# A change to a kernel

A Trainium2 kernel in raw Bass. Each change is traced through the code before it is run; then its result is given, and at the end why.

## The inputs

From the reference program:

~~~python
kernel_name = 'mk_gnn_resnorm_d4_gnn_r64_0a89d3'
~~~

The reference program's inputs, by name, type and shape:

~~~text
x: float32 [100000, 48]
src: int32 [25000]
dst: int32 [25000]
edge_attr_40: float32 [25000, 40]
edge_attr_48: float32 [25000, 48]
edge_weight: float32 [25000]
node_type_119: int32 [100000]
node_vec: float32 [100000]
L0_gnn_eps: float32 [1]
L1_gnn_W: float32 [48, 48]
L1_gnn_b: float32 [48]
L2_gnn_W: float32 [48, 48]
L2_gnn_b: float32 [48]
L3_gnn_W1: float32 [48, 40]
L3_gnn_b1: float32 [48]
L3_gnn_W2: float32 [48, 48]
L3_gnn_b2: float32 [48]
L3_gnn_emb: float32 [119, 32]
L3_gnn_adaptW: float32 [32, 32]
L3_gnn_gamma: float32 [48]
L3_gnn_beta: float32 [48]
~~~

## The kernel

This version passes the check below. Parts that the changes do not touch are left out, as marked.

~~~python
from contextlib import ExitStack, contextmanager
import concourse.bass as bass
from concourse import mybir
P = 128
D = 48
N = 100000
CN = 784
NP = P * CN
E = 25000
CE = 196
EP = P * CE
R = 28
H = 14
NBLK = CE // R
DBLK = CN // R
PER = DBLK // NBLK
XW = 52
YW = D + 1
RW = 99
DIS, PLACE = D + 49, D + 50
A_DIM = 40
EW = 91
Z = 120
G = 32
EPS = 1e-5
SORT_C = 256
REC_PAIRS, SRC_PAIRS, LAST_PAIRS = 6, (2, 3, 4, 5), 4
SORT_P = EP // SORT_C
GROUPS = -(-CE // 8)
EARLY = {10: 0, 11: 1, 12: 2, 13: 3}
MESSAGES = {24 * (c - 3) // 10: c for c in range(4, 14)}
SKIP = float(1 << 20)
HALF_NODES = NP // 2
UP, DOWN = 256 - HALF_NODES, 65536 + 256 + HALF_NODES - 1
F32 = mybir.dt.float32
I32 = mybir.dt.int32
I16 = mybir.dt.int16
BF16 = mybir.dt.bfloat16
class Count:
    def __init__(self, sem, step=1):
        self.sem, self.step, self.n, self.turn = sem, step, 0, 0
    def add(self):
        self.n += self.step
        return self.step
    def up(self, times=1):
        self.n += self.step * times
        return self.now()
    def now(self):
        return self.turn + self.n
def sort_turns():
    now, turns = 0, []
    for m in range(1, 16):
        if m > 8:
            turns.append(now)
            now = (now + 1 + m - 8) % 2
            turns.append(now)
            now = (now + 1) % 2
        now = (now + min(m, 8)) % 2
    return turns, now
@contextmanager
def loop(eng, times, per):
    with eng.Fori(0, times) as i:
        before = {c: c.n for c in per}
        for c, k in per.items():
            c.turn = i * (k * c.step)
        yield i
        for c, k in per.items():
            assert c.n - before[c] == k * c.step, (c.sem, c.n - before[c], k * c.step)
            c.turn = 0
    for c, k in per.items():
        c.n = before[c] + times * k * c.step
def bass_gnn(nc, A, OUT):
    ALU, ACT, X = mybir.AluOpType, mybir.ActivationFunctionType, mybir.AxisListType.X
    ctx = ExitStack()
    with ctx:
        def sb(name, shape, dt=F32):
            return ctx.enter_context(nc.sbuf_tensor(name, shape, dt))
        def ps(name):
            return ctx.enter_context(nc.psum_tensor(name, [P, 512], F32))
        def sem(name):
            return ctx.enter_context(nc.semaphore(name))
        def dram(name, shape, dt=F32):
            return nc.dram_tensor(name, shape, dt, kind="Internal").ap()
        XA = dram("xa_table", [NP, XW])
# ... lines 85 to 87 left out
        REC = dram("edge_records", [EP, RW])
        RECB = dram("records_by_src", [EP, RW])
        H2 = dram("h2_by_src", [EP, D])
        SRC_D = dram("src_by_dst", [EP + 2], I32)
        DST_D = dram("dst_by_dst", [EP + 2], I32)
        EW_D = dram("ew_by_dst", [EP])
        EA48_D = dram("ea48_by_dst", [EP, D])
        EA40_D = dram("ea40_by_dst", [A_DIM, CE, P])
        ZT = dram("types_of_src", [CE, P], BF16)
        SRT = dram("sorted_src", [P * SORT_C + 2], I32)
        def blk(table, k, w=D):
            return table.rearrange("(p c) d -> p c d", p=P)[:, bass.ds(k * R, R), 0:w]
        MG = sb("MG", [P, 1 + CE, D])
        M = MG[:, 1:1 + CE, :]
        XD = sb("XD", [P, CE, XW])
        XS = XD[:, :, 0:D]
        GX = sb("GX", [P, CE, RW - D])
# ... lines 105 to 114 left out
        w1c = sb("w1c", [98, 96])
# ... lines 116 to 128 left out
        end = sb("end", [P, CE])
# ... lines 130 to 138 left out
        ident = sb("ident", [P, P])
# ... lines 140 to 189 left out
        va, vb = (doflat[:, 1100 + k * SORT_C:1100 + (k + 1) * SORT_C] for k in range(2))
        pos2 = doflat[:, 1100 + 2 * SORT_C:1100 + 3 * SORT_C].bitcast(I32)
# ... lines 192 to 202 left out
        psT = [ps("psT0"), ps("psT1")]
# ... lines 204 to 210 left out
        ROWS = tuple(f"rows{c}" for c in range(CE // H))
        S = {n: sem(n) for n in (
# ... lines 213 to 216 left out
            "hot", "lane_ready", "lane_hot", "counted", "deg_done", "col_ready", "xa_ld0", "xa_ld1", "xa_done",
            "ld0", "ld1", "in_free", "out_ready", "st0", "st1", "short_done",
            "centered", "squared", "var_ready", "std_ready",
            "fill0", "fill1", "ring_free", "scanned", "xs_free", "sc0", "sc1", "stage_free",
            "rows_ready", "rows_new", "idx_ready", "s_done",
            "h_ready", "trans", "hT_ready", "mm", "mm_used", "ask_act", "act_done", "ask_pe", "pe_done",
            "mlp_ld0", "mlp_ld1", "mlp_ld2", "mlp_ld3", "mlp_free", "hots", "mlp_t", "mlp_a", "mlp_o", "mlp_g",
            "mlp_used",
            "rec_ready", "rec_st", "srt_ready", "srt_st", "srt_ld",
            "rb_st0", "rb_st1", "rb_ld0", "rb_ld1", "ring_read", "h2_ready", "h2_st", "by_src", "w1c", "srt_in", "kept",
            "zt_ready", "zt_st", "z_ld0", "z_ld1", "z_free") + ROWS}
        FROM_DMA = ("look", "g_ld", "g_fill", "g_st", "consts", "edges", "ea48", "xa_ld0", "xa_ld1", "ld0", "ld1",
                    "st0", "st1", "fill0", "fill1", "sc0", "sc1", "mlp_ld0", "mlp_ld1", "mlp_ld2", "mlp_ld3", "rec_st",
                    "srt_st", "srt_ld", "rb_st0", "rb_st1", "rb_ld0", "rb_ld1", "h2_st", "srt_in", "zt_st", "z_ld0", "z_ld1") + ROWS
        def views(*names):
            return [Count(S[n], 16 if n in FROM_DMA else 1) for n in names]
        block = ctx.enter_context(nc.Block())
        @block.sync
        def _(sp):
            consts, edges, ea48, look = views("consts", "edges", "ea48", "look")
            for to, of in ((dstI[:, :], A["dst"][1:EP + 1]), (t0[:, :].bitcast(I32), A["dst"][2:EP + 2])):
                sp.dma_start(to, of.rearrange("(p c) -> p c", p=P)).then_inc(look.sem, look.add())
            for to, name in ((ident[:], "ident"), (iota, "iota"), (iotaz[:], "iotaz"), (identb[:], "identb"),
                             (w1b[:], "w1b"), (w2b[:], "w2b"), (embT, "embT"), (adT, "adT"), (psgn[:], "psgn"), (pos, "pos")):
                sp.dma_start(to, A[name]).then_inc(consts.sem, consts.add())
            sp.wait_ge(S["w1c"], 3)
            for a in range(2):
                f, d = slice(a * A_DIM, (a + 1) * A_DIM), slice(a * D, (a + 1) * D)
# ... lines 245 to 248 left out
            for at, of in ((0, 0), (D + 1, D)):
                sp.dma_start(w1c[at:at + D, :], A["w1b"][of:of + D, :]).then_inc(consts.sem, consts.add())
            sp.dma_start(w1c[2 * D + 1:2 * D + 2, :], A["w1b"][2 * D:2 * D + 1, :]).then_inc(consts.sem, consts.add())
            for j, name in enumerate(("b2", "gamma", "beta")):
                sp.dma_start(rows[:, j, :], A[name].broadcast_to([P, D])).then_inc(consts.sem, consts.add())
# ... lines 254 to 282 left out
            def load_edges(src, dst, weight, ea):
                n, m = edges.n, ea48.n
                for to, of in ((srcI[:, :], src[1:EP + 1]), (dstI[:, :], dst[1:EP + 1]),
                               (t0[:, :].bitcast(I32), dst[2:EP + 2]), (cnt[:, :].bitcast(I32), dst[0:EP]),
                               (ew, weight)):
                    sp.dma_start(to, of.rearrange("(p c) -> p c", p=P)).then_inc(edges.sem, edges.add())
                sp.dma_start(M, ea.rearrange("(p c) d -> p c d", p=P)).then_inc(ea48.sem, ea48.add())
                sp.dma_start(vb[0:SORT_P, :].bitcast(I32), src[1:EP + 1].rearrange("(p c) -> p c", p=SORT_P)
                             ).then_inc(S["srt_in"], 16)
                edges.n, ea48.n = n, m
            sp.wait_ge(S["flag"], 1)
# ... lines 294 to 297 left out
            with sp.Else():
                load_edges(A["src"], A["dst"], A["ew"], A["ea48"])
            sp.dma_start(pos2, A["pos"]).then_inc(S["srt_in"], 16)
            ld, st = views("ld0", "ld1"), views("st0", "st1")
            xld = views("xa_ld0", "xa_ld1")
            col_ready, = views("col_ready")
            def xa_load(h, k):
                sp.dma_start(din[:, h, :], blk(A["xaux"], k, XW).rearrange("p c d -> p (c d)")
                    ).then_inc(xld[h].sem, xld[h].add())
            def xa_store(h, k):
                sp.wait_ge(col_ready.sem, col_ready.up())
                sp.dma_start(blk(XA, k, XW).rearrange("p c d -> p (c d)"), din[:, h, :]
                    ).then_inc(st[h].sem, st[h].add())
# ... lines 311 to 324 left out
            def load(h, k, table, w):
                sp.wait_ge(in_free.sem, in_free.up())
                sp.dma_start(din[:, h, 0:R * w], blk(table, k, w).rearrange("p c d -> p (c d)")
                    ).then_inc(ld[h].sem, ld[h].add())
            def store(h, k, tables):
                sp.wait_ge(out_ready.sem, out_ready.up())
                for buf, table in tables:
                    sp.dma_start(blk(table, k, buf.shape[3]), buf[:, h, :, :]).then_inc(st[h].sem, st[h].add())
# ... lines 333 to 348 left out
            srt_ready, srt_st, srt_ld = views("srt_ready", "srt_st", "srt_ld")
            sp.wait_ge(srt_ready.sem, srt_ready.up())
            sp.dma_start(SRT[1:P * SORT_C + 1].rearrange("(p c) -> p c", p=P), vb[:, :].bitcast(I32)
                ).then_inc(srt_st.sem, srt_st.add())
# ... lines 353 to 358 left out
            zt = ZT.rearrange("c p -> (c p)").rearrange("(o e) -> o e", o=1)
            sp.wait_ge(S["zt_st"], 16 * 2)
            def edge_features(of):
                counts = mld + z_ld + [mfree, z_free]
                before = [m.n for m in counts]
                for k in range(GROUPS):
                    sp.wait_ge(z_free.sem, z_free.up())
                    n = min(8, CE - 8 * k) * P
                    sp.dma_start(zb[k % 2][:, 0:n], zt[:, 8 * k * P:8 * k * P + n].broadcast_to([Z, n])
# ... lines 368 to 377 left out
            with sp.Else():
                edge_features(A["ea40T"])
            sp.wait_ge(srt_ready.sem, srt_ready.up())
            for at, to in ((1, zs), (2, dstS), (0, cnt)):
                sp.dma_start(to[:, :].bitcast(I32), SRT[at:at + EP].rearrange("(p c) -> p c", p=P)
# ... lines 383 to 392 left out
            def scattered():
                sp.wait_ge(s_done.sem, s_done.up(2))
# ... lines 395 to 397 left out
        def _(pool):
# ... lines 399 to 403 left out
            def gather_turn(table, w, of, c, **skip):
                h = c % 2
                pool.wait_ge(ring_free.sem, ring_free.up())
                for t in range(H):
                    pool.indirect_dma_start(
                        ring[:, h, t, 0:w], None, table,
                        bass.IndirectOffsetOnAxis(ap=of[:, c * H + t:c * H + t + 1], axis=0), **skip
                            ).then_inc(fill[h].sem, fill[h].add())
            rows, xs_free = views(*ROWS), views("xs_free")[0]
            def gather_in_place(table, w, of, free=None):
                for c in range(CE // H):
                    if free:
                        pool.wait_ge(free.sem, free.up())
                    for t in range(c * H, c * H + H):
                        pool.indirect_dma_start(
                            XD[:, t, 0:w], None, table, bass.IndirectOffsetOnAxis(ap=of[:, t:t + 1], axis=0)
                                ).then_inc(rows[c].sem, rows[c].add())
            def gather(table, w, of, first=0, **skip):
                for c in range(first, CE // H):
                    gather_turn(table, w, of, c, **skip)
                for h in range(2):
                    pool.wait_ge(fill[h].sem, fill[h].now())
            rb_st, (ring_read,) = views("rb_st0", "rb_st1"), views("ring_read")
            def ring_used(h):
                pool.wait_ge(ring_read.sem, ring_read.up())
                pool.wait_ge(rb_st[h].sem, rb_st[h].up())
            def gather_records(of):
                for c in range(CE // H):
                    if c >= 2:
                        ring_used(c % 2)
                    gather_turn(REC, RW, of, c)
            def gather_x2(of):
                for c in range(2):
                    ring_used(c)
                    gather_turn(X2, D, of, c)
                gather(X2, D, of, first=2)
# ... lines 440 to 454 left out
            def sort_edges():
                g_own, g_fill, g_free = views("g_pool", "g_fill", "g_free")
                pool.wait_ge(S["g_places"], 1)
                with loop(pool, CE // H, {g_own: 1, g_fill: H, g_free: 1}) as c:
                    nc.gpsimd.tensor_copy(idx[:, 0, :], srcI[:, bass.ds(c * H, H)]).then_inc(g_own.sem, g_own.add())
                    pool.wait_ge(g_own.sem, g_own.now())
                    pool.sem_inc(S["pool_turns"], 1)
                    for t in range(H):
# ... lines 463 to 486 left out
            gather_x2(srcI)
            pool.wait_ge(S["h2_st"], 16 * NBLK)
            gather(H2, D, put4, bounds_check=last_edge, oob_is_err=False)
            pool.wait_ge(short_done.sem, short_done.up())
# ... lines 491 to 493 left out
        def _(act):
# ... lines 495 to 504 left out
            def before(c, h):
                nc.scalar.activation(terms[:, h, :, 0:1],
                                     MG[:, bass.ds(c * H, 1), :].rearrange("p c d -> p d c"), ACT.Copy
                                     ).then_inc(spread.sem, spread.add())
                nc.scalar.activation(mask[:, :, 1:H + 1],
                                     cont[:, bass.ds(c * H, H)].unsqueeze(1).broadcast_to([P, D, H]),
                                     ACT.Copy).then_inc(spread.sem, spread.add())
            def give_back(c, h):
                act.wait_ge(scanned.sem, scanned.up())
                nc.scalar.activation(M[:, bass.ds(c * H, H), :],
                                     sums[:, h, :, 1:H + 1].rearrange("p d c -> p c d"), ACT.Copy
                                     ).then_inc(returned.sem, returned.add())
                act.wait_ge(returned.sem, returned.now())
            def squares(units):
                for h, u in units:
                    act.wait_ge(centered.sem, centered.up())
                    nc.scalar.activation(sq[:, h, :, :], u, ACT.Square).then_inc(S["squared"], 1)
            def roots(units, scale=1.0 / D):
                for h, u in units:
                    act.wait_ge(var_ready.sem, var_ready.up())
                    nc.scalar.activation(std[:, h, :], var[:, h, :], ACT.Sqrt, bias=lneps[:, 0:1],
                                         scale=scale).then_inc(S["std_ready"], 1)
            def norm(units, scale=1.0 / D):
                squares(units)
                roots(units, scale)
            def evacuate(groups=range(4), tall=96):
                for g in groups:
                    w = 256 if g == 3 else 512
                    act.wait_ge(trans.sem, trans.up())
                    nc.scalar.activation(hT[0:tall, g % 2, 0:w], psT[g % 2][0:tall, 0:w], ACT.Copy
                                         ).then_inc(S["hT_ready"], 1)
            def to_stage(of, i):
                act.wait_ge(rows_new.sem, rows_new.up())
                for h in range(2):
                    act.wait_ge(stage_free.sem, stage_free.up())
                    nc.scalar.activation(stage[:, h, :, :], of[:, bass.ds((2 * i + h) * H, H), :], ACT.Copy
                                         ).then_inc(S["rows_ready"], 1)
            def function(of, what=ACT.Sqrt):
                act.wait_ge(ask.sem, ask.up())
                nc.scalar.activation(of, of, what).then_inc(S["act_done"], 1)
            pair = [(0, du[:, 0, :, :]), (1, du[:, 1, :, :])]
            xld = views("xa_ld0", "xa_ld1")
            def degrees(k):
                for h in range(2):
                    act.wait_ge(xld[h].sem, xld[h].up())
                    rows_of, cols = din[:, h, :].rearrange("p (c w) -> p c w", w=XW), bass.ds((k + h) * R, R)
                    nc.scalar.activation(rows_of[:, :, D + 2], cum[:, cols], ACT.Copy).then_inc(own.sem, own.add())
                    nc.scalar.activation(rows_of[:, :, D + 3], deg[:, cols], ACT.Copy).then_inc(own.sem, own.add())
                    act.wait_ge(own.sem, own.now())
                    act.sem_inc(S["col_ready"], 1)
# ... lines 555 to 568 left out
            for k in range(0, DBLK, 2):
                degrees(k)
            act.wait_ge(S["zt_ready"], 1)
            for a in range(2):
                act.dma_start(ZT[a * (CE // 2):(a + 1) * (CE // 2), :], ztb[:, a, :]).then_inc(S["zt_st"], 16)
            for _ in range(DBLK // 2):
                norm(pair, c2s[:, 0:1])
            def to_stage1(c):
                if c % 2 == 0:
                    act.wait_ge(rows_new.sem, rows_new.up())
                h, cols = c % 2, bass.ds(c * H, H)
                act.wait_ge(stage_free.sem, stage_free.up())
                nc.scalar.activation(stage1[:, h, :, 0:D], XS[:, cols, :], ACT.Copy).then_inc(own.sem, own.add())
                nc.scalar.activation(stage1[:, h, :, D], XD[:, cols, D + 3], ACT.Copy).then_inc(own.sem, own.add())
                act.wait_ge(own.sem, own.now())
                act.sem_inc(S["rows_ready"], 1)
            STAGED = {0: (0, 1), 2: (2,), 4: (3,)}
# ... lines 586 to 589 left out
            def short1(n):
                if n + 4 < CE // H:
                    to_stage1(n + 4)
                ahead = n < DBLK // 2 - 1
                evacuate(tall=97)
                if ahead:
                    evacuate((0, 1), 97)
                squares(pair)
                if ahead:
                    evacuate((2, 3), 97)
                roots(pair)
# ... lines 601 to 626 left out
            def update():
                evacuate()
                norm(pair[:1])
# ... lines 630 to 642 left out
            def dense_pair():
                squares(pair)
                for h in range(2):
                    act.wait_ge(var_ready.sem, var_ready.up())
                    nc.scalar.activation(std[:, h, :], var[:, h, :], ACT.Sqrt, bias=lneps[:, 0:1], scale=1.0 / D
                                         ).then_inc(own.sem, own.add())
                    nc.scalar.activation(std2[:, h, :], var[:, h, :], ACT.Sqrt, bias=eps2[:, 0:1],
                                         scale=(1.0 + EPS) / D).then_inc(own.sem, own.add())
                    act.wait_ge(own.sem, own.now())
                    act.sem_inc(S["std_ready"], 1)
                norm(pair)
            def records(c, h):
                cols = bass.ds(c * H, H)
                act.wait_ge(fill[h].sem, fill[h].up(H))
                act.dma_start(by_src[:, cols, :], ring[:, h, :, :]).then_inc(rb_st[h].sem, rb_st[h].add())
                nc.scalar.activation(nv[:, cols], ring[:, h, :, 2 * D], ACT.Copy).then_inc(own.sem, own.add())
                nc.scalar.activation(put4[:, cols], ring[:, h, :, PLACE], ACT.Copy).then_inc(own.sem, own.add())
                act.wait_ge(own.sem, own.now())
                act.sem_inc(S["ring_free"], 1)
                before(c, h)
                give_back(c, h)
            record_turn = {own: 4, scanned: 2, spread: 4, returned: 2, fill[0]: H, fill[1]: H, rb_st[0]: 1, rb_st[1]: 1}
            act.wait_ge(S["by_src"], 1)
            for i in range(REC_PAIRS):
                for h in range(2):
# ... lines 668 to 673 left out
            def rows_of_src(c):
                h = c % 2
                act.wait_ge(fill[h].sem, fill[h].up(H))
                nc.scalar.activation(XS[:, c * H:(c + 1) * H, :], ring[:, h, :, 0:D], ACT.Copy
                                     ).then_inc(own.sem, own.add())
                act.wait_ge(own.sem, own.now())
                if c >= CE // H - 2:
                    refill(h)
                act.sem_inc(S["ring_free"], 1)
                act.sem_inc(S["kept"], 1)
            def refill(h):
                nc.scalar.activation(ring[:, h, :, 0:D], rows[:, 0, :].unsqueeze(1).broadcast_to([P, H, D]), ACT.Copy
                                     ).then_inc(own.sem, own.add())
                act.wait_ge(own.sem, own.now())
            def load_back(c, h):
                act.dma_start(back[:, h, :, :], by_src[:, bass.ds(c * H, H), :]).then_inc(rb_ld[h].sem, rb_ld[h].add())
            KEPT_EARLY = {0: (0,), 1: (1,), 3: (2,), 4: (3,), 6: (4,)}
            KEPT_LATE = {0: (5,), 1: (6,), 2: (7, 8), 3: (9, 10), 4: (11, 12), 5: (13,)}
            h2_rows = H2.rearrange("(p c) d -> p c d", p=P)
            for i in range(NBLK):
                evacuate()
                cols = bass.ds(i * R, R)
                act.wait_ge(h2_ready.sem, h2_ready.up())
                act.dma_start(h2_rows[:, cols, :], M[:, cols, :]).then_inc(h2_st.sem, h2_st.add())
                for c in KEPT_EARLY.get(i, ()):
                    rows_of_src(c)
# ... lines 700 to 702 left out
            for i in range(NBLK):
# ... lines 704 to 706 left out
                for c in KEPT_LATE.get(i, ()):
                    rows_of_src(c)
            act.wait_ge(h2_st.sem, h2_st.now())
            ring_read.n = 2 * CE // H
            def terms_of(c, h, last=False):
                act.wait_ge(ring_read.sem, ring_read.up())
                refill(h)
                act.sem_inc(S["ring_free"], 1)
# ... lines 715 to 747 left out
        def _(pe):
            T = nc.tensor
# ... lines 750 to 752 left out
            pe.wait_ge(S["init"], 1)
            def flip():
                pe.wait_ge(ask.sem, ask.up())
                T.transpose(psG[0:D + 1, 0:P], tail[:, :], ident[:, :]).then_inc(S["pe_done"], 1)
            def flip_back(at):
                pe.wait_ge(ask.sem, ask.up())
                T.transpose(psG[:, P:P + D + 1], shT[:, at:at + P], ident[0:D + 1, 0:D + 1]).then_inc(S["pe_done"], 1)
            def product(blocks, weights, w=D):
                tall = D + w
                def turn(k):
                    rows_of, h = blocks[k // 4]
                    g = k % 4
                    if g == 0 and h is not None:
                        pe.wait_ge(ld[h].sem, ld[h].up())
                    for j in range(2 if g == 3 else 4):
                        at = 2 * (4 * g + j) * w
                        last = T.transpose(psT[g % 2][0:tall, j * P:(j + 1) * P], rows_of[:, at:at + tall], ident[:, :])
                    last.then_inc(S["trans"], 1)
# ... lines 771 to 804 left out
            with pe.If(unsorted != 0):
                sort_edges()
            T.matmul(psG[0:G, 0:Z], adT, embT, start=True, stop=True).then_inc(S["pe_done"], 1)
            pe.wait_ge(ask.sem, ask.up())
            T.matmul(psG[0:Z, 0:Z], embT, aez, start=True, stop=True).then_inc(S["pe_done"], 1)
            flip()
            flip()
            pe.sem_inc(S["counted"], 4)
            lane_hot, = views("lane_hot")
            def count_edges(g, start, stop):
                pe.wait_ge(hot.sem, hot.up())
                if g == 0:
                    pe.wait_ge(lane_hot.sem, lane_hot.up())
                for c in range(2):
                    last = T.matmul((psA, psB)[c][:, 0:CN // 2], ohp[:, lane_hot.n % 2, g, :],
                                    ohc[:, g, c * (CN // 2):(c + 1) * (CN // 2)],
                                    start=start, stop=stop, skip_group_check=True)
                last.then_inc(S["counted"], 1)
            for g in range(4):
                count_edges(g, g == 0, False)
            for i in range(CE // 4 - 2):
                for g in range(4):
                    count_edges(g, False, False)
            for g in range(4):
                count_edges(g, False, g == 3)
            flip()
            flip_back(0)
            for n in sort_turns()[0]:
                pe.wait_ge(ask.sem, ask.up())
                for h in range(2):
                    last = T.transpose(psT[0][:, h * P:(h + 1) * P], (vb, va)[n][:, h * P:(h + 1) * P], ident[:, :])
                last.then_inc(S["pe_done"], 1)
            pe.wait_ge(ask.sem, ask.up())
            for a in range(2):
                last = T.transpose(psT[0][0:CE // 2, a * P:(a + 1) * P], zs[:, a * (CE // 2):(a + 1) * (CE // 2)], ident[:, :])
            last.then_inc(S["pe_done"], 1)
            flip()
            flip_back(0)
            for h in range(2):
                ld[h].n = 16 * DBLK // 2
            for i in range(NBLK):
                for _ in range(PER // 2):
# ... lines 847 to 849 left out
            def hidden(k):
                pe.wait_ge(mld[k % 3].sem, mld[k % 3].up(2))
                pe.sem_inc(S["pe_turns"], 1)
                T.matmul(psA[0:2 * D, :], wm1[:, :], eaT[k % 3], start=True, stop=True).then_inc(S["mlp_t"], 1)
# ... lines 854 to 875 left out
            def products(weights):
                for i in range(NBLK):
                    pe.wait_ge(h_ready.sem, h_ready.up())
                    product([(su_rows, None)], weights)
# ... lines 880 to 889 left out
        def _(dve):
            V = nc.vector
            own, = views("dve")
            def one(instruction):
                instruction.then_inc(own.sem, own.add())
                dve.wait_ge(own.sem, own.now())
            def along(t, w=D):
                return t.unsqueeze(2).broadcast_to([P, t.shape[1], w])
            def down(t, n=R):
                return t.unsqueeze(1).broadcast_to([P, n, t.shape[1]])
# ... lines 900 to 904 left out
            def ask_act():
                dve.sem_inc(S["ask_act"], 1)
                dve.wait_ge(act_done.sem, act_done.up())
            def ask_pe():
                dve.sem_inc(S["ask_pe"], 1)
                dve.wait_ge(pe_done.sem, pe_done.up())
            V.memset(hT[:, :, :], 1.0).then_inc(own.sem, own.add())
            V.memset(lneps[:, :], EPS).then_inc(own.sem, own.add())
            V.memset(w1c[32:64, :], 0.0).then_inc(S["w1c"], 1)
            V.memset(wm1[:, :], 0.0).then_inc(S["w1c"], 1)
            V.memset(wm2[:, :], 0.0).then_inc(S["w1c"], 1)
            V.memset(eps2[:, :], EPS * EPS).then_inc(own.sem, own.add())
            V.memset(zero1[:, :], 0.0).then_inc(own.sem, own.add())
# ... lines 918 to 935 left out
            one(V.tensor_copy(tail[:, :], carry[:, 0:1].broadcast_to([P, D + 1])))
            ask_pe()
            one(V.tensor_reduce(carry[0:1, 1:2], psG[0:1, 0:P], X, ALU.add))
            one(V.tensor_scalar(carry[0:1, 1:2], carry[0:1, 1:2], 1.5, None, ALU.is_gt))
            one(V.tensor_copy(flag[:, 0:1], carry[0:1, 1:2]))
            dve.sem_inc(S["flag"], 1)
            def sort(own, ask, answered, pos):
                def one(instruction):
                    instruction.then_inc(own.sem, own.add())
                    dve.wait_ge(own.sem, own.now())
                keys = vb[0:SORT_P, :]
                vi = keys.bitcast(I32)
                one(V.tensor_copy(va[0:SORT_P, :], vi))
                yield
                one(V.memset(vb[96:P, :], 3.4028234e38))
                yield
                one(V.tensor_scalar(keys, va[0:SORT_P, :], 2.0, float(UP - DOWN), ALU.mult, ALU.add))
                yield
                one(V.scalar_tensor_tensor(keys, va[0:SORT_P, :], float(HALF_NODES), keys, ALU.is_ge, ALU.mult))
# ... lines 955 to 966 left out
                def compare(d):
                    (lo, hi), (a, b) = ([v[:, :].rearrange("p (b two d) -> p b two d", two=2, d=d)[:, :, j, :]
                                         for j in range(2)] for v in now)
                    V.tensor_tensor(a, lo, hi, ALU.min).then_inc(own.sem, own.add())
                    one(V.tensor_tensor(b, lo, hi, ALU.max))
                    now.reverse()
                def turned():
                    answered()
                    one(V.tensor_copy(now[1][:, :], psT[0][:, 0:SORT_C]))
                    now.reverse()
                def negate(m):
                    v = now[0][:, :].rearrange("p (b two d) -> p b two d", two=2, d=1 << m)[:, :, 1, :]
                    one(V.tensor_scalar(v, v, -1.0, None, ALU.mult))
                for m in range(1, 16):
                    if m >= 9:
                        one(V.tensor_scalar(now[0][:, :], now[0][:, :], psgn[:, m - 8:m - 7], None, ALU.mult))
                        ask()
                        yield "turn"
                        turned()
                        yield
                        for b in range(m - 9, -1, -1):
                            compare(1 << b)
                            if b:
                                yield
                        ask()
                        yield "turn"
                        turned()
                        yield
                    elif m == 8:
                        negate(7)
                        yield
                        one(V.tensor_scalar(now[0][:, :], now[0][:, :], psgn[:, 0:1], None, ALU.mult))
                        yield
# ... lines 1000 to 1008 left out
                assert now[0] is vb
            def sort_edges():
                g_own, g_turned, g_trans, g_copied = views("g_dve", "g_turned", "g_trans", "g_copied")
                def ask():
                    dve.sem_inc(S["g_ask"], 1)
                def answered():
                    dve.wait_ge(g_turned.sem, g_turned.up())
                dve.wait_ge(S["g_ld"], 16)
                for _ in sort(g_own, ask, answered, pos):
                    pass
                dve.sem_inc(S["g_sorted"], 1)
                dve.wait_ge(S["g_ld"], 48)
                V.tensor_scalar(srcI[:, :], srcI[:, :], 0x7FFF, None, ALU.bitwise_and).then_inc(g_own.sem, g_own.add())
                dve.wait_ge(g_own.sem, g_own.now())
                dve.sem_inc(S["g_places"], 1)
                dve.sem_inc(g_copied.sem, g_copied.up())
                with loop(dve, CE // H, {g_trans: H, g_copied: H}) as c:
                    for t in range(H):
                        dve.wait_ge(g_trans.sem, g_trans.up())
# ... lines 1028 to 1032 left out
            with dve.If(unsorted != 0):
                sort_edges()
            dve.wait_ge(pe_done.sem, pe_done.up())
            one(V.tensor_copy(aez, psG[0:G, 0:Z]))
            ask_pe()
            one(V.tensor_copy(logit[:, :], psG[0:Z, 0:Z]))
            def flipped(to, column):
                one(V.tensor_copy(tail[:, :], column.broadcast_to([P, D + 1])))
                ask_pe()
                one(V.tensor_copy(to[:, :], psG[0:D + 1, 0:P]))
            def order(key, after, before):
                V.tensor_tensor(end[:, :], key, after, ALU.not_equal).then_inc(own.sem, own.add())
                one(V.tensor_tensor(cont[:, :], key, before, ALU.is_equal))
                V.tensor_scalar(carry[:, 0:1], end[:, CE - 1:CE], -1.0, 1.0, ALU.mult, ALU.add
                    ).then_inc(own.sem, own.add())
                one(V.tensor_scalar(pre[:, :], key, key[:, 0:1], cont[:, 0:1], ALU.is_equal, ALU.mult))
                one(V.tensor_scalar(suf[:, :], key, key[:, CE - 1:CE], carry[:, 0:1], ALU.is_equal, ALU.mult))
                flipped(fullT, pre[:, CE - 1:CE])
            def writers(node):
                one(V.tensor_scalar(t0[:, :], end[:, :], -SKIP, SKIP, ALU.mult, ALU.add))
                one(V.tensor_tensor(t0[:, :], t0[:, :], node, ALU.add))
                one(V.tensor_copy(put[:, :], t0[:, :]))
                dve.sem_inc(S["idx_ready"], 1)
# ... lines 1056 to 1067 left out
            one(V.tensor_scalar(tmpf, colf, 0.0, None, ALU.is_lt))
            V.tensor_tensor(parf, parf, tmpf, ALU.subtract).then_inc(own.sem, own.add())
            one(V.scalar_tensor_tensor(colf, tmpf, float(CN), colf, ALU.mult, ALU.add))
            one(V.tensor_scalar(tmpf, colf, float(CN), None, ALU.is_ge))
            V.tensor_tensor(parf, parf, tmpf, ALU.add).then_inc(own.sem, own.add())
            one(V.scalar_tensor_tensor(colf, tmpf, -float(CN), colf, ALU.mult, ALU.add))
            V.tensor_copy(lane, iota[:, 0:P]).then_inc(own.sem, own.add())
            one(V.tensor_scalar(minus, parf, -1.0, None, ALU.mult))
            dve.sem_inc(S["lane_ready"], 1)
            for i in range(CE // R):
                for t in range(R):
                    g = t % 4
                    dve.wait_ge(counted.sem, counted.up())
                    V.tensor_scalar(ohc[:, g, :], iota[:, :], colf[:, bass.ds(i * R + t, 1)], None, ALU.is_equal
                                    ).then_inc(S["hot"], 1)
            dve.wait_ge(counted.sem, counted.up(4))
            V.tensor_copy(deg[:, 0:CN // 2], psA[:, 0:CN // 2]).then_inc(own.sem, own.add())
            one(V.tensor_copy(deg[:, CN // 2:CN], psB[:, 0:CN // 2]))
            one(V.tensor_tensor_scan(cum, deg[:, :], deg[:, :], 0.0, ALU.add, ALU.max))
            V.memset(shT[:, 0:1], 0.0).then_inc(own.sem, own.add())
            one(V.tensor_copy(tail[:, :], cum[:, CN - 1:CN].broadcast_to([P, D + 1])))
            ask_pe()
            one(V.tensor_copy(tailT[:, :], psG[0:D + 1, 0:P]))
            one(V.tensor_tensor_scan(shT[:, 1:P + 1], tailT[:, :], tailT[:, :], 0.0, ALU.add, ALU.max))
            ask_pe()
            one(V.tensor_copy(carry[:, :], psG[:, P:P + D + 1]))
            one(V.tensor_scalar(none, deg[:, :], 0.0, SKIP, ALU.is_equal, ALU.mult))
            one(V.tensor_scalar(cum, cum, carry[:, 0:1], -1.0, ALU.add, ALU.add))
            one(V.tensor_tensor(cum, cum, none, ALU.add))
            one(V.tensor_scalar(none, deg, 1.0, None, ALU.min))
            one(V.tensor_scalar(deg, deg, 1.0, None, ALU.max))
            ask_act()
            one(V.reciprocal(deg, deg))
            one(V.tensor_tensor(deg, deg, none, ALU.mult))
            dve.sem_inc(S["deg_done"], 1)
            mask_row, terms_row, sums_row = (t.rearrange("p d c -> p (d c)") for t in (
                mask[:, :, :], terms[:, :, :, :].rearrange("p h d c -> p (h d) c"),
                sums[:, :, :, :].rearrange("p h d c -> p (h d) c")))
            def scan(h):
                part = slice(h * D * (H + 1), (h + 1) * D * (H + 1))
                return V.tensor_tensor_scan(sums_row[:, part], mask_row, terms_row[:, part], 0.0, ALU.mult, ALU.add)
            def summed(h, parts=3):
                dve.wait_ge(spread.sem, spread.up(parts))
                scan(h).then_inc(S["scanned"], 1)
            dve.wait_ge(S["srt_in"], 32)
            def ask():
                dve.sem_inc(S["ask_pe"], 1)
            def answered():
                dve.wait_ge(pe_done.sem, pe_done.up())
            ordering = sort(own, ask, answered, pos2)
            def sort_to_turn():
                for step in ordering:
                    if step == "turn":
                        break
            dve.wait_ge(S["ea48"], 16)
            for i in range(2 * NBLK):
                dve.wait_ge(rows_in[i].sem, rows_in[i].up(H))
                cols = bass.ds(i * H, H)
                V.tensor_tensor(terms[:, 0, :, 1:H + 1].rearrange("p d c -> p c d"), M[:, cols, :], XS[:, cols, :],
                                ALU.add
                                ).then_inc(own.sem, own.add())
                V.tensor_copy(mask[:, :, 1:H + 1], cont[:, cols].unsqueeze(1).broadcast_to([P, D, H])
                              ).then_inc(own.sem, own.add())
                V.tensor_copy(zs[:, cols], XD[:, cols, D + 1].bitcast(I32)).then_inc(own.sem, own.add())
                one(V.tensor_copy(terms[:, 0, :, 0:1], MG[:, bass.ds(i * H, 1), :].rearrange("p c d -> p d c")))
                one(V.tensor_scalar(terms[:, 0, :, 1:H + 1], terms[:, 0, :, 1:H + 1], 0.0, None, ALU.max))
                one(scan(0))
                dve.sem_inc(S["xs_free"], 1)
                one(V.tensor_copy(M[:, cols, :], sums[:, 0, :, 1:H + 1].rearrange("p d c -> p c d")))
                for _ in range(2 if i == 1 else 1):
                    sort_to_turn()
            for _ in ordering:
                pass
            dve.sem_inc(S["srt_ready"], 1)
            for h in range(2):
                st[h].n = 16 * DBLK // 2
            def counts(of):
                one(V.tensor_tensor_scan(cnt[:, :], cont[:, :], of, 0.0, ALU.mult, ALU.add))
            def carries(with_counts):
                V.memset(shT[:, 0:1], 0.0).then_inc(own.sem, own.add())
                V.tensor_copy(tail[:, 0:D], M[:, CE - 1, :]).then_inc(own.sem, own.add())
                one(V.tensor_copy(tail[:, D:D + 1], cnt[:, CE - 1:CE]))
                ask_pe()
# ... lines 1151 to 1158 left out
            def carried(cols, mask=pre, n=R, work=su):
                one(V.tensor_tensor(work[:, :, :], along(mask[:, cols]), down(shift), ALU.mult))
                one(V.tensor_tensor(M[:, cols, :], M[:, cols, :], work[:, :, :], ALU.add))
            mean, inverse, shift = mu, srs, carry[:, 0:D]
            def norm(units, factor=None, free=False, stores=False, keep=None):
                for h, x, u, out in units:
                    V.tensor_reduce(mean[:, h, :], x, X, ALU.add).then_inc(own.sem, own.add())
# ... lines 1166 to 1190 left out
            DU = [du[:, h, :, :] for h in range(2)]
            DO = [do[:, h, :, :] for h in range(2)]
            pair = [(h, DU[h], DU[h], DO[h]) for h in range(2)]
            def wide(h, w):
                return din[:, h, 0:R * w].rearrange("p (c w) -> p c w", w=w)[:, :, 0:D]
            ask_pe()
            one(V.tensor_copy(ztb[:, :, :], psT[0][0:CE // 2, 0:2 * P].rearrange("c (a p) -> c a p", a=2)))
            dve.sem_inc(S["zt_ready"], 1)
# ... lines 1199 to 1227 left out
            def taken(h, x):
                for g in range(4):
                    n = 4 if g == 3 else 8
                    dve.wait_ge(mm.sem, mm.up())
                    V.scalar_tensor_tensor(DU[h][:, 8 * g:8 * g + n, :],
                                           psO[(4 * h + g) % 6][:, 0:n * D].rearrange("p (c d) -> p c d", d=D), 0.0,
                                           x(g, n), ALU.max, ALU.add).then_inc(mm_used.sem, mm_used.add())
            ring_read, = views("ring_read")
            def messages(h):
                dve.wait_ge(fill[h].sem, fill[h].up(H))
                V.tensor_tensor(terms[:, h, :, 1:H + 1].rearrange("p d c -> p c d"), ring[:, h, :, 0:D],
                                along(ring[:, h, :, D]), ALU.mult).then_inc(ring_read.sem, ring_read.add())
                dve.wait_ge(ring_read.sem, ring_read.now())
                dve.sem_inc(S["ring_free"], 1)
                summed(h, 2)
# ... lines 1243 to 1269 left out
            dve.sem_inc(S["z_free"], 2)
# ... lines 1271 to 1273 left out
            def one_hots(k):
                n = min(8, CE - 8 * k) * P
                dve.wait_ge(z_ld[k % 2].sem, z_ld[k % 2].up())
                one(V.tensor_scalar(zT[:, k % 2, 0:n], zb[k % 2][:, 0:n], zcol[0:Z, 0:1], None, ALU.is_equal))
                dve.sem_inc(S["hots"], 1)
                dve.sem_inc(S["z_free"], 1)
# ... lines 1280 to 1312 left out
            dve.sem_inc(S["srt_ready"], 1)
# ... lines 1314 to 1363 left out
            dve.sem_inc(S["by_src"], 1)
# ... lines 1365 to 1395 left out
            def records(h):
                dve.wait_ge(fill[h].sem, fill[h].up(H))
                V.tensor_tensor(terms[:, h, :, 1:H + 1].rearrange("p d c -> p c d"), ring[:, h, :, 0:D],
                                along(ring[:, h, :, DIS]), ALU.mult).then_inc(S["ring_read"], 1)
                dve.wait_ge(S["ring_read"], ring_read.up())
                summed(h, 2)
            pair_turn = {ld[0]: 1, ld[1]: 1, st[0]: 1, st[1]: 1, squared: 4, std_ready: 4}
            PAIR = 4 + 4 + 2 + 2 + 2 + NORM2
# ... lines 1404 to 1428 left out
                dve.sem_inc(S["h2_ready"], 1)
# ... lines 1430 to 1441 left out
                V.tensor_tensor(u, ring[:, h, :, 0:D], back[:, h, :, 0:D], ALU.add).then_inc(S["ring_read"], 1)
# ... lines 1443 to 1473 left out
            def norm_half(out):
                one(V.tensor_reduce(muP[:, 0, 0:H], half, X, ALU.add))
                V.scalar_tensor_tensor(half, along(muP[:, 0, 0:H]), -1.0 / D, half, ALU.mult, ALU.add
                                       ).then_inc(S["centered"], 1)
                dve.wait_ge(squared.sem, squared.up())
                V.tensor_reduce(var[:, 0, 0:H], sq[:, 0, 0:H, :], X, ALU.add).then_inc(S["var_ready"], 1)
                dve.wait_ge(std_ready.sem, std_ready.up())
                one(V.reciprocal(srsP[:, 0, 0:H], std[:, 0, 0:H]))
                one(V.tensor_tensor(out, half, along(srsP[:, 0, 0:H]), ALU.mult))
# ... lines 1483 to 1494 left out
def kernel(**inputs):
# ... lines 1496 to 1501 left out
    def padded(a, rows, width):
        out = np.zeros((rows, width), a.dtype)
        out[:a.shape[0], :a.shape[1]] = a
        return out
    def edges(a):
        return np.concatenate([[-1], a, np.full(EP - E, NP - 1), [-1]]).astype(np.int32)
    def twice(w, b):
        out = np.zeros((97, 96), f32)
        out[0:D, 0:D] = w.T
        out[D:96, D:96] = w.T
        out[96, 0:D] = b
        out[96, D:96] = b
        return out
# ... lines 1515 to 1528 left out
        now = (place >> (m - 8)) & 1 if m < 15 else 0
        psgn[:, m - 8] = (1 - 2 * now) * (1 - 2 * ((place >> (m - 9)) & 1))
    arrays = {
# ... lines 1532 to 1537 left out
        "iota": np.tile(np.arange(CN, dtype=np.int16), (P, 1)),
        "iotaz": np.tile(np.arange(Z), (P, 1)).astype(ml_dtypes.bfloat16),
# ... lines 1540 to 1550 left out
    aps = {k: nc.dram_tensor(f"in_{k}", a.shape, mybir.dt.from_np(a.dtype), kind="ExternalInput").ap()
           for k, a in arrays.items()}
    out = nc.dram_tensor("out", [NP, D], F32, kind="ExternalOutput").ap()
# ... lines 1554 to 1557 left out
~~~

## The check

Each version is built for the chip and then run in the instruction-level simulator with its race detector on. The run must end, and the outputs must be finite and agree with the reference within bounds. A version can fail by a data race, a semaphore race, a deadlock, NaN or inf, wrong values, a read of memory that it has not written, or a refusal by the build. The simulator fills memory that was never written with NaN and refuses most reads of bytes that still belong to an earlier tile. The race detector takes semaphore waits and drains, with what follows from them, as order. Queue order serves between TensorE's matmuls and transposes, except in the row-tile case below; on another engine it does not order a compute instruction's write after an earlier compute instruction's read, whatever the distance. It also counts as data races, when nothing orders them, two engines on one PSUM bank and 32-partition quadrant, reads included; two matmuls from different row tiles of one tiling mode into one bank and quadrant; and two Pool instructions in which different Q7 cores both read or both write the same 16 partitions, the cores being counted from each operand's start partition. A wait on an engine's compute instruction covers its earlier compute instructions. Most reads of SBUF or PSUM bytes last written under another tensor's name are refused, padding included.

## Change 1, to the kernel above

~~~diff
--- before.py
+++ after.py
@@ -24,6 +24,7 @@
 G = 32
 EPS = 1e-5
 SORT_C = 256
+AHEAD = 4
 REC_PAIRS, SRC_PAIRS, LAST_PAIRS = 6, (2, 3, 4, 5), 4
 SORT_P = EP // SORT_C
 GROUPS = -(-CE // 8)
@@ -57,6 +58,13 @@
             now = (now + 1) % 2
         now = (now + min(m, 8)) % 2
     return turns, now
+def sort_asks():
+    steps = 60
+    asks = []
+    for m in range(9, 16):
+        asks += [steps + 1, steps + 2 + m - 7]
+        steps += 2 + m - 8 + 2 + 9
+    return asks
 @contextmanager
 def loop(eng, times, per):
     with eng.Fori(0, times) as i:
@@ -223,8 +231,8 @@
             "mlp_ld0", "mlp_ld1", "mlp_ld2", "mlp_ld3", "mlp_free", "hots", "mlp_t", "mlp_a", "mlp_o", "mlp_g",
             "mlp_used",
             "rec_ready", "rec_st", "srt_ready", "srt_st", "srt_ld",
-            "rb_st0", "rb_st1", "rb_ld0", "rb_ld1", "ring_read", "h2_ready", "h2_st", "by_src", "w1c", "srt_in", "kept",
-            "zt_ready", "zt_st", "z_ld0", "z_ld1", "z_free") + ROWS}
+            "rb_st0", "rb_st1", "rb_ld0", "rb_ld1", "ring_read", "h2_ready", "h2_st", "by_src", "w1c", "srt_in", "kept", "placed",
+            "sorted", "zt_ready", "zt_st", "z_ld0", "z_ld1", "z_free") + ROWS}
         FROM_DMA = ("look", "g_ld", "g_fill", "g_st", "consts", "edges", "ea48", "xa_ld0", "xa_ld1", "ld0", "ld1",
                     "st0", "st1", "fill0", "fill1", "sc0", "sc1", "mlp_ld0", "mlp_ld1", "mlp_ld2", "mlp_ld3", "rec_st",
                     "srt_st", "srt_ld", "rb_st0", "rb_st1", "rb_ld0", "rb_ld1", "h2_st", "srt_in", "zt_st", "z_ld0", "z_ld1") + ROWS
@@ -414,6 +422,8 @@
                 for c in range(CE // H):
                     if free:
                         pool.wait_ge(free.sem, free.up())
+                    elif c == AHEAD:
+                        pool.wait_ge(S["placed"], 1)
                     for t in range(c * H, c * H + H):
                         pool.indirect_dma_start(
                             XD[:, t, 0:w], None, table, bass.IndirectOffsetOnAxis(ap=of[:, t:t + 1], axis=0)
@@ -820,20 +830,18 @@
                                     ohc[:, g, c * (CN // 2):(c + 1) * (CN // 2)],
                                     start=start, stop=stop, skip_group_check=True)
                 last.then_inc(S["counted"], 1)
-            for g in range(4):
-                count_edges(g, g == 0, False)
-            for i in range(CE // 4 - 2):
-                for g in range(4):
-                    count_edges(g, False, False)
-            for g in range(4):
-                count_edges(g, False, g == 3)
+            def sort_turn(n):
+                pe.wait_ge(ask.sem, ask.up())
+                for h in range(2):
+                    last = T.transpose(psT[0][:, h * P:(h + 1) * P], (vb, va)[n][:, h * P:(h + 1) * P], ident[:, :])
+                last.then_inc(S["pe_done"], 1)
+            turns = dict(zip(sort_asks(), sort_turns()[0]))
+            for c in range(CE):
+                count_edges(c % 4, c == 0, c == CE - 1)
+                if c in turns:
+                    sort_turn(turns[c])
             flip()
             flip_back(0)
-            for n in sort_turns()[0]:
-                pe.wait_ge(ask.sem, ask.up())
-                for h in range(2):
-                    last = T.transpose(psT[0][:, h * P:(h + 1) * P], (vb, va)[n][:, h * P:(h + 1) * P], ident[:, :])
-                last.then_inc(S["pe_done"], 1)
             pe.wait_ge(ask.sem, ask.up())
             for a in range(2):
                 last = T.transpose(psT[0][0:CE // 2, a * P:(a + 1) * P], zs[:, a * (CE // 2):(a + 1) * (CE // 2)], ident[:, :])
@@ -942,7 +950,6 @@
             def sort(own, ask, answered, pos):
                 def one(instruction):
                     instruction.then_inc(own.sem, own.add())
-                    dve.wait_ge(own.sem, own.now())
                 keys = vb[0:SORT_P, :]
                 vi = keys.bitcast(I32)
                 one(V.tensor_copy(va[0:SORT_P, :], vi))
@@ -980,14 +987,14 @@
                 for m in range(1, 16):
                     if m >= 9:
                         one(V.tensor_scalar(now[0][:, :], now[0][:, :], psgn[:, m - 8:m - 7], None, ALU.mult))
+                        yield
                         ask()
                         yield "turn"
                         turned()
                         yield
                         for b in range(m - 9, -1, -1):
                             compare(1 << b)
-                            if b:
-                                yield
+                            yield
                         ask()
                         yield "turn"
                         turned()
@@ -1015,7 +1022,7 @@
                     dve.wait_ge(g_turned.sem, g_turned.up())
                 dve.wait_ge(S["g_ld"], 16)
                 for _ in sort(g_own, ask, answered, pos):
-                    pass
+                    dve.wait_ge(g_own.sem, g_own.now())
                 dve.sem_inc(S["g_sorted"], 1)
                 dve.wait_ge(S["g_ld"], 48)
                 V.tensor_scalar(srcI[:, :], srcI[:, :], 0x7FFF, None, ALU.bitwise_and).then_inc(g_own.sem, g_own.add())
@@ -1074,12 +1081,29 @@
             V.tensor_copy(lane, iota[:, 0:P]).then_inc(own.sem, own.add())
             one(V.tensor_scalar(minus, parf, -1.0, None, ALU.mult))
             dve.sem_inc(S["lane_ready"], 1)
+            dve.wait_ge(S["srt_in"], 32)
+            def ask():
+                dve.sem_inc(S["ask_pe"], 1)
+            def answered():
+                dve.wait_ge(pe_done.sem, pe_done.up())
+            step_done, = views("sorted")
+            ordering = sort(step_done, ask, answered, pos2)
+            steps = []
+            def sort_step():
+                if step_done.n:
+                    dve.wait_ge(step_done.sem, step_done.now())
+                steps.append(next(ordering, "end"))
             for i in range(CE // R):
                 for t in range(R):
                     g = t % 4
                     dve.wait_ge(counted.sem, counted.up())
                     V.tensor_scalar(ohc[:, g, :], iota[:, :], colf[:, bass.ds(i * R + t, 1)], None, ALU.is_equal
                                     ).then_inc(S["hot"], 1)
+                    if steps[-1:] != ["end"]:
+                        sort_step()
+            assert steps[-1] == "end" and [j for j, step in enumerate(steps) if step == "turn"] == sort_asks(), (
+                len(steps), [j for j, step in enumerate(steps) if step == "turn"], sort_asks())
+            dve.sem_inc(S["srt_ready"], 1)
             dve.wait_ge(counted.sem, counted.up(4))
             V.tensor_copy(deg[:, 0:CN // 2], psA[:, 0:CN // 2]).then_inc(own.sem, own.add())
             one(V.tensor_copy(deg[:, CN // 2:CN], psB[:, 0:CN // 2]))
@@ -1091,6 +1115,7 @@
             one(V.tensor_tensor_scan(shT[:, 1:P + 1], tailT[:, :], tailT[:, :], 0.0, ALU.add, ALU.max))
             ask_pe()
             one(V.tensor_copy(carry[:, :], psG[:, P:P + D + 1]))
+            dve.sem_inc(S["placed"], 1)
             one(V.tensor_scalar(none, deg[:, :], 0.0, SKIP, ALU.is_equal, ALU.mult))
             one(V.tensor_scalar(cum, cum, carry[:, 0:1], -1.0, ALU.add, ALU.add))
             one(V.tensor_tensor(cum, cum, none, ALU.add))
@@ -1109,16 +1134,6 @@
             def summed(h, parts=3):
                 dve.wait_ge(spread.sem, spread.up(parts))
                 scan(h).then_inc(S["scanned"], 1)
-            dve.wait_ge(S["srt_in"], 32)
-            def ask():
-                dve.sem_inc(S["ask_pe"], 1)
-            def answered():
-                dve.wait_ge(pe_done.sem, pe_done.up())
-            ordering = sort(own, ask, answered, pos2)
-            def sort_to_turn():
-                for step in ordering:
-                    if step == "turn":
-                        break
             dve.wait_ge(S["ea48"], 16)
             for i in range(2 * NBLK):
                 dve.wait_ge(rows_in[i].sem, rows_in[i].up(H))
@@ -1134,11 +1149,6 @@
                 one(scan(0))
                 dve.sem_inc(S["xs_free"], 1)
                 one(V.tensor_copy(M[:, cols, :], sums[:, 0, :, 1:H + 1].rearrange("p d c -> p c d")))
-                for _ in range(2 if i == 1 else 1):
-                    sort_to_turn()
-            for _ in ordering:
-                pass
-            dve.sem_inc(S["srt_ready"], 1)
             for h in range(2):
                 st[h].n = 16 * DBLK // 2
             def counts(of):
~~~

### Trace

1. The hunks in order.
 - `AHEAD = 4` is a Python constant.
 - `sort_asks()` lists the step indices at which the sort asks TensorE.
 - Semaphores "placed" and "sorted" are added, both stepping by 1.
 - `gather_in_place` waits for `placed` at `c == AHEAD` when no `free` is given.
 - TensorE: the counting is unrolled over `c in range(CE)`, and the sort's transposes into `psT[0]` go between counts.
 - `sort`: `one` loses its wait, and yields are added after the sign multiply and after the last row compare.
 - `sort_edges` waits on `g_own` after each yielded step.
 - Vector: the `srt_in` wait moves ahead of the count loop, the sort (`va`, `vb`, `pos2`, `psT[0]`) moves into it, and `srt_ready` moves up.
 - `placed` is incremented after the copy into `carry`.
 - The sort steps leave the message loop.

2. Counting matmuls. The old order was 4 + 47*4 + 4 = 196 calls, start on the first and stop on the last. The new call is `count_edges(c % 4, c == 0, c == CE - 1)`, 196 calls with g = 0,1,2,3 repeating. `lane_hot` is still taken at g = 0, and `lane_hot.n % 2` advances as before. Flags, slots and counts are identical.

3. Do the PSUM groups of `psA` and `psB` survive the interleaved transposes? The transposes write `psT[0]`, a separate `[P, 512]` F32 tensor of 2 KiB, hence its own bank. The Trainium skill's PSUM page says a first matmul clears written-bits only in the bank it writes. The open counts keep their bits.

4. Do the turns on both sides line up? For m = 9, starting at step 60: sign multiply 60, ask 61, turned 62, one compare 63, ask 64, turned 65. `sort_asks` gives 61 and 60+2+2 = 64. The increment is 2+1+2+9 = 14, so m = 10 starts at 74, which leaves eight steps, 66 to 73, for the distances 128 to 1. For m = 10: ask 75, compares 77 and 78, ask 79; the formula gives 75 and 79. Over m = 9 to 15 the increments sum to 7*13 + 28 = 119, so the last block ends near step 179, and 196 calls are available. The base of 60 rests on lines of `sort` left out. The build asserts it, so a mismatch would be a refusal; nothing printed contradicts it. The 14 asks match the 14 entries of `sort_turns()[0]`.

5. Can the two engines wait on each other? At trip 0, Vector waits for `counted` 1; TensorE has added 4. At trip 61, Vector issues `hot` number 62, then step 61 performs `ask()`. TensorE does count 61, waits for that ask and transposes. At trip 62, Vector needs `counted` 63; counts 0 to 58 plus the initial 4 suffice, so TensorE's turn is not blocked behind it. Then `turned()` waits for `pe_done`, whose ask is already out. At the last trip, 195, no turn is left. Then `counted.up(4)` asks for 200 = 4 + 196. No cycle appears.

6. The `ask_pe` and `pe_done` stream. Old order: flip and flip_back after counting, then 14 turns, then the `zs` transposes. New order on TensorE: 14 turns, flip, flip_back, `zs`. Vector asks 14 times in the loop, then for `tail`, then for `shT`. The same running `Count` serves both helpers, in matching order, so each threshold has one possible meeting increment.

7. Are the sort's own hazards still covered without a wait in `one`? `sort_step` waits for `step_done.now()` before each `next`. The skill's VectorE page warns that back-to-back order does not make a read-after-write safe, so a wait between steps is needed. `compare` issues min and max from one source pair into disjoint outputs, so its two instructions need none between them. The sign multiply is now followed by a yield before `ask()`, so its completion is waited for before TensorE reads. The last compare before the second ask also yields, since `if b` is gone. The middle lines of `sort` are left out; each printed instruction there is followed by a yield.

8. Is the final step complete before `srt_ready`? "end" is appended by a call that first waited for everything issued up to then. Instructions after the last yield would escape; the ending lines are left out, and none printed does so. In `sort_edges`, the wait follows every yield, before the next step and before `g_sorted`.

9. `psT[0]` reuse. `turned()` copies out of it after `pe_done`. The following step waits for that copy, and the next ask comes later still, so TensorE overwrites only after the read is done. The later `zs` transposes come behind further Vector asks, and the sort reads are finished by then. Overlap of a Vector read here with counting is in different banks.

10. Do `vb` and `pos2` hold their data when the sort starts early? Sync issues both loads before its `xa` work, and Vector waits `srt_in` 32, i.e. both loads of 16. They already had to stay intact through counting in the old order, so no counting buffer may share them. `va` is different: it is now written while `colf`, `ohc` and the lane one-hots are live. The declarations of those are left out, so an overlap cannot be shown. Rows 98 to 127 of `vb` are written by the memset of `vb[96:P, :]`, before the multiply and compare steps.

11. Does the earlier `srt_ready` let Sync read too soon or too late? Sync reads `vb` after the first increment, and the sort is finished by then. Between that and the old place, the printed Vector writes go to `deg`, `cum`, `none`, `tail`, `tailT`, `shT`, `carry`, `terms`, `mask`, `sums`, `zs`, `M`. In the old order those that preceded the sort (`none`, `cum`) ran while `vb` held loaded keys. The others ran interleaved with the sort, so none can share `vb`.

12. Could `placed` deadlock Pool? Vector reaches the increment after counting, flip and flip_back, before it waits for any `rows_in`. Counting needs `lane_hot`, whose producer is left out; `minus` as a negated scalar fits a ScalarE bias, which keeps it off Pool. One increment, threshold 1, so it stays met for any later call.

13. Removed waits in the message loop. Each trip still ends with `one(V.tensor_copy(M...))`, whose wait covers the earlier Vector instructions, `zs` included. The next trip's writes to `terms` and `mask` stay ordered. `own` loses increments and waits together.

14. Forecast: the riskiest new access is the sort's read or write of `va`/`vb` between one-hots, closed by `dve.wait_ge(step_done.sem, step_done.now())` before every step. The TensorE read is closed by the new yield before `ask()`. Residual risk is a hidden overlap with `va` or a hidden step without a yield. A pass is expected.

Verdict before the run: it passes the check (chance of passing: 82 in 100).

### Result

The version passed the check.

## Why change 1 passed

A near version deadlocked:

~~~text
DeadlockException: Deadlock detected!
simulate(): machine quiescent with 33 timeline(s) still parked — deadlock:
  core 0 I-12416: parked on SemWait { wait: SyncWait { sync_type: semaphore, id: 162, ant_name: Some("mm"), wait_mode: sem_ge_imm, wait_value: Some(1), wait_reg: None }, receive_overhead_ns: 7 }
  core 0 I-2274: parked on SemWait { wait: SyncWait { sync_type: semaphore, id: 155, ant_name: Some("rows_ready"), wait_mode: sem_ge_imm, wait_value: Some(5), wait_reg: None }, receive_overhead_ns: 8 }
[cut]
~~~

From that version to this one:

~~~diff
--- before.py
+++ after.py
@@ -841,6 +841,4 @@
                 if c in turns:
                     sort_turn(turns[c])
-            flip()
-            flip_back(0)
             flip()
             flip_back(0)
~~~

The easiest place to break is the pairing between Vector's asks and TensorE's answers. Outside `sort_edges`, all of them share the `ask` and `pe_done` counts, so every TensorE `pe.wait_ge(ask.sem, ask.up())` needs one Vector increment, in the same order.

In the loop, `if c in turns: sort_turn(turns[c])` makes 14 answers. The Vector assert holds the 14 "turn" steps to `sort_asks()`. The asks for `tail` and `shT` follow, met by exactly one `flip()` and one `flip_back(0)`. The `zs` transposes and the next pair come after those.

The near version had a second pair directly after the turns. It consumed two later asks and answered them with the wrong transposes. Vector saw `pe_done` rise and went on, while TensorE was still owed two asks. Vector then likely parked on `mm` at 1 in `taken`, since TensorE never reached the products. The `rows_ready` wait at 5 is likely downstream. The message does not print TensorE's own wait.

The sort's data order is kept by `dve.wait_ge(step_done.sem, step_done.now())` before each step and by the yield before `ask()`. The VectorE skill page says back-to-back order does not make a read-after-write safe. The pairing rule comes from the code.

On a chip. No chip run of this version is shown, and a pass in the simulator leaves that open.

The trace in hindsight. Step 6 decided the case: it listed the asks and answers in order, and the near version breaks exactly that list. Steps 4 and 5 recount correctly: asks 61, 64, 75 and 79, an end near step 179, and `counted` at 200.

Step 11 is false. It says "those that preceded the sort (`none`, `cum`)" and "The others ran interleaved with the sort". In the old order the printed writes to `deg`, `tail`, `tailT`, `shT` and `carry` also preceded the sort; only `terms`, `mask`, `sums`, `zs` and `M` were interleaved.

Steps 4, 7, 8 and 10 rested on left-out lines of `sort` or on buffer declarations. Step 12's "which keeps it off Pool" was a guess. The pass settles the base of 60 through the assert, and shows no race or deadlock from these places in the simulator.

To carry over. When handshakes that share one ask count and one answer count are moved into another loop, list the asks on one engine against the answers on the other, in order, and check that a moved or duplicated answer leaves neither side owed one.
